# A change to a kernel

A Trainium2 kernel in raw Bass. Each change is traced through the code before it is run; then its result is given, and at the end why.

## The inputs

From the reference program:

~~~python
kernel_name = 'mk_conv_seq_d4_conv_nchw256_r4_36d872'
~~~

The reference program's inputs, by name, type and shape:

~~~text
x: float32 [4, 64, 16, 16]
L0_conv_Wq: float32 [32, 64]
L0_conv_bq: float32 [32]
L0_conv_Wk: float32 [32, 64]
L0_conv_bk: float32 [32]
L0_conv_Wv: float32 [64, 64]
L0_conv_bv: float32 [64]
L1_conv_Wf: float32 [8, 64]
L1_conv_bf: float32 [8]
L1_conv_Wg: float32 [8, 64]
L1_conv_bg: float32 [8]
L1_conv_Wh: float32 [64, 64]
L1_conv_bh: float32 [64]
L1_conv_gamma: float32 [1]
L2_conv_Wq: float32 [64, 64]
L2_conv_Wk: float32 [64, 64]
L2_conv_Wv: float32 [64, 64]
L2_conv_gamma: float32 [1]
L3_conv_gn_w: float32 [64]
L3_conv_gn_b: float32 [64]
L3_conv_qkv_w: float32 [192, 64]
L3_conv_qkv_b: float32 [192]
L3_conv_proj_w: float32 [64, 64]
L3_conv_proj_b: float32 [64]
L3_conv_gproj_w: float32 [64, 64]
L3_conv_gproj_b: float32 [64]
~~~

## The kernel

This version passes the check below. Parts that the changes do not touch are left out, as marked.

~~~python
from contextlib import ExitStack
import numpy as np
import concourse.bass as bass
from concourse import mybir
B, C, N = 4, 64, 256
PAIRS = 2
P = 128
HALF = N // 2
HID0 = 32
HID1 = 8
HEADS, HD = 8, 8
GROUP = 2
# ... lines 13 to 15 left out
K_LOW = (1, 3)
QUAD = 32
MAXROW = KINDS3 * HD
HPG = P // QUAD
EPS = 1e-5
# ... lines 21 to 27 stand in the diff
        "gn_w", "gn_b", "proj_b", "gproj_b"]
def places():
    at, where, spans = 0, {}, []
    for group in GROUPS:
        first = at
# ... lines 33 to 51 left out
def conv_attention_chain(nc: bass.Bass, x: bass.AP, pack: bass.AP, out: bass.AP):
    f32, f32r = mybir.dt.float32, mybir.dt.float32r
    ALU, ACT, AX = mybir.AluOpType, mybir.ActivationFunctionType, mybir.AxisListType
# ... lines 55 to 57 left out
    A_ORDER, BC_ORDER = layer3_bank_items()
    A_ITEM = {item: n for n, item in enumerate(A_ORDER)}
    BC_ITEM = {item: n for n, item in enumerate(BC_ORDER)}
    R = range(PAIRS)
    with ExitStack() as ctx:
        def sb(name, shape, dt=f32):
            return ctx.enter_context(nc.sbuf_tensor(name, shape, dt))
        def pair_sb(name, shape, dt=f32):
            return [sb(f"{name}{p}", shape, dt) for p in R]
        def pair_sem(name):
            return [ctx.enter_context(nc.semaphore(f"{name}{p}")) for p in R]
        W = sb("W", [P, width])
        def w(name):
            a, n = where[name]
            return W[:, a:a + n]
        def col(name):
            a = where["cols"][0] + COLS.index(name)
            return W[:, a:a + 1]
# ... lines 76 to 81 stand in the diff
        V = pair_sb("V", [P, 2, P])
        VS = pair_sb("VS", [P, 2, P])
        M1 = pair_sb("M1", [P, N], f32r)
        F1 = pair_sb("F1", [C, N], f32r)
        G1 = pair_sb("G1", [C, N], f32r)
        NM = [[sb(f"NM{p}{b}", [P, 2]) for b in range(2)] for p in R]
        SUM = [[sb(f"SUM{p}{b}", [P, 2]) for b in range(2)] for p in R]
        RS = [[sb(f"RS{p}{b}", [P, 2]) for b in range(2)] for p in R]
        E = [[sb(f"E{p}{b}", [P, 2, N]) for b in range(2)] for p in R]
        ET = [[sb(f"ET{p}{b}", [P, 2, N]) for b in range(2)] for p in R]
        ST6 = pair_sb("ST6", [P, 6])
        MV = pair_sb("MV", [P, 2])
        GM = pair_sb("GM", [P, 8])
        half_pow = sb("half_pow", [P, 1])
        XN = pair_sb("XN", [P, N])
# ... lines 97 to 99 left out
        QKS = [[sb(f"QKS{p}{i}", [P, 2, N], f32r) for i in range(3)] for p in R]
        KM = [[sb(f"KM{p}{i}", [P, HPG, N], f32r) for i in range(3)] for p in R]
# ... lines 102 to 109 left out
        OT = pair_sb("OT", [P, N])
        Y = pair_sb("Y", [P, N])
        PS = [ctx.enter_context(nc.psum_tensor(f"PS{p}", [P, 2048], f32)) for p in R]
        bank_a = [PS[p][:, 0:512] for p in R]
        bank_b = [PS[p][:, 512:1024] for p in R]
        bank_c = [PS[p][:, 1024:1536] for p in R]
        bank_d = [PS[p][:, 1536:2048] for p in R]
        bank_bc = [PS[p][:, 512:1536] for p in R]
        x_loaded = pair_sem("x_loaded")
        w_loaded = [ctx.enter_context(nc.semaphore(f"w_loaded{g}")) for g in range(len(GROUPS))]
        prep_vector = ctx.enter_context(nc.semaphore("prep_vector"))
# ... lines 121 to 126 stand in the diff
        exps = pair_sem("exps")
        recips = pair_sem("recips")
        divided = pair_sem("divided")
        turned = pair_sem("turned")
        turned_out = pair_sem("turned_out")
        turned_out1 = pair_sem("turned_out1")
        mixed = pair_sem("mixed")
        x_new = pair_sem("x_new")
        stat = pair_sem("stat")
        group_mean, rstd, xn_out, gfeat_made = (pair_sem(n) for n in
                                                ("group_mean", "rstd", "xn_out", "gfeat_made"))
        q_high, q_low, k_high, k_low = (pair_sem(n) for n in ("q_high", "q_low", "k_high", "k_low"))
        a_full, bc_full = pair_sem("a_full"), pair_sem("bc_full")
        maxima3, max_high = pair_sem("maxima3"), pair_sem("max_high")
        max_parts, aug_out = pair_sem("max_parts"), pair_sem("aug_out")
        stack_out, km_out = pair_sem("stack_out"), pair_sem("km_out")
        exps3, mixed3 = pair_sem("exps3"), pair_sem("mixed3")
        o_out, recips3, on_out, ot_out = (pair_sem(n) for n in ("o_out", "recips3", "on_out", "ot_out"))
# ... lines 145 to 161 left out
        def _(pool):
            for p in R:
                pool.memset(Ks[p][:, :, :], 0.0).then_inc(prep_pool, 1)
            for p in R:
                pool.memset(AUGW[p][:, :, :].bitcast(f32), 0.0).then_inc(prep_pool, 1)
                for b in range(2):
                    pool.memset(VA[p][b][:, :, :, :], 0.0).then_inc(prep_pool, 1)
            for k in sel:
                pool.memset(sel[k][:, :, :].bitcast(f32), 0.0).then_inc(prep_pool, 1)
            pool.memset(half_pow[:, :], -0.5).then_inc(prep_pool, 1)
            pool.wait_ge(prep_pool, ZEROED)
            for p in R:
                for b in range(2):
                    pool.memset(VA[p][b][:, :, :, HD:HD + 1], 1.0).then_inc(prep_pool, 1)
            pool.wait_ge(w_loaded[1], 16)
            pool.wait_ge(w_loaded[2], 16)
            pool.tensor_copy(ident_r[:, :], ident).then_inc(prep_pool, 1)
            fold = w("fold").rearrange("p (h d) -> p h d", d=HD)
            for side, low in (("q", Q_LOW), ("k", K_LOW)):
                for kind in range(KINDS3):
# ... lines 182 to 201 stand in the diff
                return t[rows, half * HALF:(half + 1) * HALF]
            def values(p, lhs, weights):
                for half in range(2):
                    mm = pe.matmul(bank_c[p][:, half * P:(half + 1) * P],
                                   lhs[:, half * HALF:(half + 1) * HALF], weights,
                                   start=True, stop=True)
                mm.then_inc(v_made[p], 1)
            def project(layer, p):
                if layer == 0:
                    pe.wait_ge(x_loaded[p], 16)
                    if p == 0:
                        pe.wait_ge(w_loaded[0], 16)
                else:
                    if p == 0:
                        pe.wait_ge(w_loaded[layer], 16)
                    pe.wait_ge(x_new[p], layer)
# ... lines 218 to 254 stand in the diff
                    pe.wait_ge(divided[p], 4)
                else:
                    pe.wait_ge(turned_out[p], layer // 2 + 1)
                    pe.wait_ge(turned_out1[p], layer // 2 + 1)
                lhs, rhs = (VS[p], E[p]) if layer == 1 else (V[p], ET[p])
                for m in range(2):
                    for b in range(2):
                        mm = pe.matmul(bank_c[p][b * C:(b + 1) * C, 0:N],
# ... lines 263 to 295 stand in the diff
                    return
                name, *at = A_ORDER[A_ITEM[item] - 1]
                if name == "score":
                    pe.wait_ge(maxima3[p], HPG * at[0] + at[1] + 1)
                elif name == "aug":
                    pe.wait_ge(aug_out[p], at[0] + 1)
                elif name == "turn":
                    pe.wait_ge(on_out[p], at[0] + 1)
                else:
                    pe.wait_ge(ot_out[p], 1)
# ... lines 306 to 316 left out
            def stacks(s, p):
# ... lines 318 to 320 left out
                if s == 0:
                    pe.wait_ge(prep_pool, PREPARED)
# ... lines 323 to 325 left out
                for i, (side, hi, lo) in enumerate((("q", QH, QL), ("k", KH, KL))):
                    for part, t in (("h", hi), ("l", lo)):
                        lhs = sel[side + part][rows, g * HPG:(g + 1) * HPG, :]
                        mm = pe.matmul(bank_b[p][:, i * N:(i + 1) * N],
                                       lhs.rearrange("c h r -> c (h r)"), t[p][rows, :],
                                       start=(part == "h"), stop=(part == "l"))
# ... lines 332 to 338 stand in the diff
                                   KM[p][s % 3][:, j, :], start=True, stop=True)
                mm.then_inc(a_full[p], 1)
            def max_rows(s, p):
                a_turn(p, ("aug", s))
                pe.wait_ge(max_parts[p], s + 1)
                for half in range(2):
                    mm = pe.matmul(bank_a[p][:, half * HALF:(half + 1) * HALF],
                                   AUGW[p][:, half, :], ident_r[:, :], start=True, stop=True)
                mm.then_inc(a_full[p], 1)
            def score_t(s, two, p):
# ... lines 349 to 370 left out
            def turn3(b, p):
                a_turn(p, ("turn", b))
                pe.wait_ge(o_out[p], b + 1)
                for half in range(2):
                    for g in range(2):
                        i = 2 * half + g
                        tp = pe.transpose(bank_a[p][:, i * P:(i + 1) * P],
                                          OS[p][:, g, half * HALF:(half + 1) * HALF], ident)
                tp.then_inc(a_full[p], 1)
            def back3(p):
                a_turn(p, ("back",))
                pe.wait_ge(on_out[p], 2)
                for half in range(2):
                    tp = pe.transpose(bank_a[p][:, half * HALF:(half + 1) * HALF],
                                      ON[p][:, half, :, :].rearrange("q b c -> q (b c)"), ident)
                tp.then_inc(a_full[p], 1)
            def out3(p):
                a_turn(p, ("out",))
# ... lines 389 to 478 stand in the diff
                act.wait_ge(bc_full[p], BC_ITEM[("stacks", s)] + 1)
                if s >= 3:
                    act.wait_ge(bc_full[p], BC_ITEM[("score_t", s - 3, 1)] + 1)
                act.activation(QKS[p][s % 3][:, 1, :], bank_b[p][:, N:2 * N], ACT.Identity,
                               bias=col("ones_rows")).then_inc(stack_out[p], 1)
                act.activation(QKS[p][s % 3][:, 0, :], bank_b[p][:, 0:N], ACT.Copy)\
                    .then_inc(stack_out[p], 1)
            def exps_t(s, two, p):
                act.wait_ge(bc_full[p], BC_ITEM[("score_t", s, two)] + 1)
                if s >= 2:
                    act.wait_ge(mixed3[p], s - 1)
                act.activation(E3[p][s % 2][two][:, :, :, :].rearrange("k j m q -> k (j m q)"),
                               bank_bc[p][:, :], ACT.Exp, scale=float(HD) ** -0.5)\
                    .then_inc(exps3[p], 1)
            def o_copy(b, p):
# ... lines 494 to 570 stand in the diff
                    .then_inc(turned_out1[p], 1)
            def residual(layer, p):
                dve.wait_ge(mixed[p], layer + 1)
                if layer == 0:
                    dve.tensor_tensor(X[p][:, :], bank_c[p][:, 0:N], X[p][:, :], ALU.add)\
                        .then_inc(x_new[p], 1)
# ... lines 577 to 596 stand in the diff
            def statistics(p):
# ... lines 598 to 631 stand in the diff
                    .then_inc(k_low[p], 1)
            def values3(p):
                dve.wait_ge(v_made[p], 4)
                if p == 0:
                    dve.wait_ge(prep_pool, PREPARED)
                for b in range(2):
                    src = bank_c[p][:, 0:N].rearrange("t (h b e d) -> t h b e d", h=2, b=2, d=HD)
                    bias = w("vb3")[:, 0:C].rearrange("t (e d) -> t e d", d=HD)
                    v = dve.tensor_tensor(VA[p][b][:, :, :, 0:HD], src[:, :, b],
                                          bias.unsqueeze(1).broadcast_to([P, 2, HEADS, HD]), ALU.add)
                v.then_inc(v_out[p], 1)
            def maxima_of(s, j, p):
                dve.wait_ge(a_full[p], A_ITEM[("score", s, j)] + 1)
                dve.tensor_reduce(NM3[p][:, :, j], bank_a[p].rearrange("q (h k) -> q h k", h=2),
                                  AX.X, ALU.max, negate=True).then_inc(maxima3[p], 1)
            def parts_of_maxima(s, p):
                dve.wait_ge(maxima3[p], 4 * s + 4)
                to = AUGW[p][:, :, :].rearrange("q h (j r) -> q h j r", r=QUAD)
                dve.tensor_copy(to[:, :, :, MAXROW], NM3[p][:, :, :]).then_inc(max_high[p], 1)
                dve.wait_ge(max_high[p], s + 1)
                dve.tensor_tensor(to[:, :, :, MAXROW + 1], NM3[p][:, :, :],
                                  to[:, :, :, MAXROW].bitcast(f32), ALU.subtract)\
                    .then_inc(max_parts[p], 1)
            def add_max_rows(s, p):
                dve.wait_ge(a_full[p], A_ITEM[("aug", s)] + 1)
                if s > 0:
                    dve.wait_ge(bc_full[p], BC_ITEM[("score_t", s - 1, 1)] + 1)
                dve.tensor_tensor(QSA[p][:, :], QKS[p][s % 3][:, 0, :].bitcast(f32),
                                  bank_a[p][:, 0:N], ALU.add)\
                    .then_inc(aug_out[p], 1)
            def divide3(b, p):
                item = A_ITEM[("turn", b)]
                dve.wait_ge(a_full[p], item + 1)
                src = bank_a[p].rearrange("q (i j r) -> q i j r", i=4, r=QUAD)
                dve.reciprocal(R3[p][:, :, :], src[:, :, :, HD]).then_inc(recips3[p], 1)
                dve.wait_ge(recips3[p], b + 1)
                for half in range(2):
                    d = dve.tensor_tensor(
                        ON[p][:, half, b, :].rearrange("q (i j d) -> q i j d", i=2, d=HD),
                        src[:, 2 * half:2 * half + 2, :, 0:HD],
# ... lines 672 to 707 stand in the diff
    def put(name, t):
        a, n = where[name]
        pack[:t.shape[0], a:a + t.shape[1]] = t
    def both(name, wt):
# ... lines 712 to 714 left out
    def column(name, v):
# ... lines 716 to 738 left out
    column("bk0", np.tile(np.concatenate([i["L0_conv_bk"], pad]), 2))
# ... lines 740 to 743 left out
    column("bq3", np.tile(qkv_b[0:C], 2))
    column("bk3", np.tile(qkv_b[C:2 * C], 2))
    for name, v in (("gn_w", i["L3_conv_gn_w"]), ("gn_b", i["L3_conv_gn_b"]),
                    ("proj_b", i["L3_conv_proj_b"]), ("gproj_b", i["L3_conv_gproj_b"])):
        column(name, np.tile(v, 2))
    rows = np.arange(P)
    column("low1", np.concatenate([np.isin(rows[:C] // HID1 % KINDS1, Q_LOW),
                                   np.isin(rows[:C] // HID1 % KINDS1, K_LOW)]))
    column("ones_rows", (rows % QUAD == MAXROW) | (rows % QUAD == MAXROW + 1))
# ... lines 753 to 758 stand in the diff
    import concourse.bacc as bacc
    from concourse.bass_utils import run_bass_kernel_spmd
    inputs = {k: np.asarray(v) for k, v in inputs.items()}
    arrays = {"x": np.ascontiguousarray(inputs["x"]), "pack": packed(inputs)}
# ... lines 763 to 768 left out
~~~

## The check

Each version is built for the chip and then run in the instruction-level simulator with its race detector on. The run must end, and the outputs must be finite and agree with the reference within bounds. A version can fail by a data race, a semaphore race, a deadlock, NaN or inf, wrong values, a read of memory that it has not written, or a refusal by the build. The simulator fills memory that was never written with NaN and refuses most reads of bytes that still belong to an earlier tile.

## Change 1, to the kernel above

~~~diff
--- before.py
+++ after.py
@@ -21,7 +21,7 @@
 GROUPS = [
     [("wq0", P), ("wk0", P), ("wv0", P), ("vb0", P), ("cols", 16)],
     [("ident", P), ("w1", P), ("wv1", P), ("vb1", P)],
-    [("wq2", P), ("wk2", P), ("wv2", P), ("fold", C), ("gavg", P), ("heads", HPG)],
+    [("wq2", P), ("wk2", P), ("wv2", P), ("fold", C), ("gavg", P), ("heads", HPG), ("eps", 2)],
     [("wq3", P), ("wk3", P), ("wv3", P), ("vb3", P), ("wg3", P), ("wp3", P)],
 ]
 COLS = ["bq0", "bk0", "b1", "low1", "gamma1", "gamma2", "bq3", "bk3", "ones_rows",
@@ -76,6 +76,7 @@
         ident = w("ident")
         ident_r = sb("ident_r", [P, P], f32r)
         low_bias1 = sb("low_bias1", [P, 1])
+        feature_bias = sb("feature_bias", [P, 2])
         X = pair_sb("X", [P, N])
         Qs = pair_sb("Q", [P, N])
         Ks = pair_sb("K", [P, 2, N])
@@ -121,6 +122,7 @@
         prep_pool = ctx.enter_context(nc.semaphore("prep_pool"))
         q_made, k_made, v_made = pair_sem("q_made"), pair_sem("k_made"), pair_sem("v_made")
         q_out, k_out, v_out = pair_sem("q_out"), pair_sem("k_out"), pair_sem("v_out")
+        k_out1 = pair_sem("k_out1")
         high_out = pair_sem("high_out")
         scores = pair_sem("scores")
         maxima = pair_sem("maxima")
@@ -182,20 +184,30 @@
                     part = side + ("l" if kind in low else "h")
                     pool.tensor_copy(sel[part][:, :, kind * HD:(kind + 1) * HD], fold)\
                         .then_inc(prep_pool, 1)
-            for p in R:
-                pool.wait_ge(stat[p], 5)
+            def group_rstd(p):
+                pool.wait_ge(stat[p], 4)
                 pool.tensor_tensor(GM[p][:, 3:4], GM[p][:, 2:3], half_pow[:, :], ALU.pow)\
                     .then_inc(rstd[p], 1)
-            for s in range(4):
-                for p in R:
-                    pool.wait_ge(stack_out[p], 2 * s + 2)
-                    if s >= 3:
-                        pool.wait_ge(bc_full[p], BC_ITEM[("score_t", s - 3, 1)] + 1)
+            def head_keys(s, p):
+                pool.wait_ge(stack_out[p], 2 * s + 1)
+                if s >= 3:
+                    pool.wait_ge(bc_full[p], BC_ITEM[("score_t", s - 3, 1)] + 1)
+                for two in range(2):
+                    heads = slice(2 * two, 2 * two + 2)
                     pool.tensor_tensor(
-                        KM[p][s % 3][:, :, :],
-                        QKS[p][s % 3][:, 1:2, :].bitcast(f32).broadcast_to([P, HPG, N]),
-                        w("heads").unsqueeze(2).broadcast_to([P, HPG, N]), ALU.mult)\
+                        KM[p][s % 3][:, heads, :],
+                        QKS[p][s % 3][:, 1:2, :].bitcast(f32).broadcast_to([P, 2, N]),
+                        w("heads")[:, heads].unsqueeze(2).broadcast_to([P, 2, N]), ALU.mult)\
                         .then_inc(km_out[p], 1)
+            group_rstd(0)
+            head_keys(0, 0)
+            group_rstd(1)
+            head_keys(1, 0)
+            head_keys(0, 1)
+            for s in range(2, 5):
+                if s < 4:
+                    head_keys(s, 0)
+                head_keys(s - 1, 1)
         @block.tensor
         def _(pe):
             def halves(t, rows, half):
@@ -218,37 +230,37 @@
                 if layer == 1:
                     pe.matmul(bank_a[p][:, 0:N], w("w1"), X[p][:, :], start=True, stop=True)\
                         .then_inc(q_made[p], 1)
-                    values(p, X[p], w("wv1"))
                     return
                 pe.matmul(bank_a[p][:, 0:N], w(f"wq{layer}"), X[p][:, :], start=True, stop=True)\
                     .then_inc(q_made[p], 1)
                 pe.matmul(bank_b[p][:, 0:N], w(f"wk{layer}"), X[p][:, :], start=True, stop=True)\
                     .then_inc(k_made[p], 1)
-                values(p, X[p], w(f"wv{layer}"))
-            def score(layer, p):
+            def score(layer, b, p):
                 pe.wait_ge(q_out[p], layer + 1)
+                if layer != 1:
+                    pe.wait_ge(k_out1[p], layer // 2 + 1)
                 pe.wait_ge(k_out[p], layer + 1)
-                for b, bank in enumerate((bank_a[p], bank_b[p])):
-                    if layer == 1:
-                        rows = slice(b * QUAD, (b + 1) * QUAD)
-                        lhs, rhs = F1[p], G1[p][rows, :]
-                    else:
-                        rows = slice(0, P)
-                        lhs, rhs = Qs[p], Ks[p][:, b, :]
-                    for half in range(2):
-                        mm = pe.matmul(bank[:, half * N:(half + 1) * N], halves(lhs, rows, half),
-                                       rhs, start=True, stop=True)
-                    mm.then_inc(scores[p], 1)
-            def turn(layer, p):
-                for b, bank in enumerate((bank_a[p], bank_b[p])):
-                    pe.wait_ge(divided[p], 2 * layer + b + 1)
-                    if layer == 0 and p == 0 and b == 0:
-                        pe.wait_ge(w_loaded[1], 16)
-                    for m in range(2):
-                        for n in range(2):
-                            tp = pe.transpose(bank[:, m * N + n * HALF:m * N + (n + 1) * HALF],
-                                              E[p][b][:, n, m * HALF:(m + 1) * HALF], ident)
-                    tp.then_inc(turned[p], 1)
+                if layer == 1:
+                    rows = slice(b * QUAD, (b + 1) * QUAD)
+                    lhs, rhs = F1[p], G1[p][rows, :]
+                else:
+                    rows = slice(0, P)
+                    lhs, rhs = Qs[p], Ks[p][:, b, :]
+                bank = (bank_a, bank_b)[b][p]
+                for half in range(2):
+                    mm = pe.matmul(bank[:, half * N:(half + 1) * N], halves(lhs, rows, half),
+                                   rhs, start=True, stop=True)
+                mm.then_inc(scores[p], 1)
+            def turn(layer, b, p):
+                bank = (bank_a, bank_b)[b][p]
+                pe.wait_ge(divided[p], 2 * layer + b + 1)
+                if layer == 0 and p == 0 and b == 0:
+                    pe.wait_ge(w_loaded[1], 16)
+                for m in range(2):
+                    for n in range(2):
+                        tp = pe.transpose(bank[:, m * N + n * HALF:m * N + (n + 1) * HALF],
+                                          E[p][b][:, n, m * HALF:(m + 1) * HALF], ident)
+                tp.then_inc(turned[p], 1)
             def mix(layer, p):
                 pe.wait_ge(v_out[p], layer + 1)
                 if layer == 1:
@@ -263,33 +275,33 @@
                                        lhs[:, m, b * C:(b + 1) * C], rhs[b][:, m, :],
                                        start=(m == 0), stop=(m == 1))
                 mm.then_inc(mixed[p], 1)
-            for layer in range(3):
-                project(layer, 0)
-                if layer > 0:
-                    mix(layer - 1, 1)
-                score(layer, 0)
-                project(layer, 1)
-                if layer != 1:
-                    turn(layer, 0)
-                score(layer, 1)
-                mix(layer, 0)
-                if layer != 1:
-                    turn(layer, 1)
+            def half_layer(layer, p, before, o):
+                project(layer, p)
+                if before in (0, 2):
+                    turn(before, 0, o)
+                values(p, X[p], w(f"wv{layer}"))
+                score(layer, 0, p)
+                if before in (0, 2):
+                    turn(before, 1, o)
+                score(layer, 1, p)
+                if before is not None:
+                    mix(before, o)
             def group_means(p):
                 pe.wait_ge(stat[p], 2)
-                pe.matmul(bank_d[p][:, 0:2], w("gavg"), MV[p][:, :], start=True, stop=True)\
+                pe.matmul(bank_d[p][:, 0:2], w("gavg"), MV[p][:, :], start=True, stop=False)
+                pe.matmul(bank_d[p][:, 0:2], w("gavg"), w("eps"), start=False, stop=True)\
                     .then_inc(group_mean[p], 1)
             def project3(p):
                 if p == 0:
                     pe.wait_ge(w_loaded[3], 16)
                 pe.wait_ge(xn_out[p], 1)
-                pe.matmul(bank_d[p][:, 0:1], w("wg3"), GM[p][:, 6:7], start=True, stop=True)\
-                    .then_inc(gfeat_made[p], 1)
                 pe.matmul(bank_a[p][:, 0:N], w("wq3"), XN[p][:, :], start=True, stop=True)\
                     .then_inc(q_made[p], 1)
                 pe.matmul(bank_b[p][:, 0:N], w("wk3"), XN[p][:, :], start=True, stop=True)\
                     .then_inc(k_made[p], 1)
-                values(p, XN[p], w("wv3"))
+                pe.wait_ge(stat[p], 7)
+                pe.matmul(bank_d[p][:, 0:1], w("wg3"), GM[p][:, 6:7], start=True, stop=True)\
+                    .then_inc(gfeat_made[p], 1)
             def a_turn(p, item):
                 if A_ITEM[item] == 0:
                     pe.wait_ge(q_low[p], 1)
@@ -332,7 +344,8 @@
                 mm.then_inc(bc_full[p], 1)
             def score3(s, j, p):
                 a_turn(p, ("score", s, j))
-                pe.wait_ge(km_out[p], s + 1)
+                pe.wait_ge(km_out[p], 2 * s + j // 2 + 1)
+                pe.wait_ge(stack_out[p], 2 * s + 2)
                 for half in range(2):
                     mm = pe.matmul(bank_a[p][:, half * N:(half + 1) * N],
                                    QKS[p][s % 3][:, 0, half * HALF:(half + 1) * HALF],
@@ -389,90 +402,120 @@
                 pe.wait_ge(ot_out[p], 1)
                 pe.matmul(bank_a[p][:, 0:N], w("wp3"), OT[p][:, :], start=True, stop=True)\
                     .then_inc(a_full[p], 1)
+            half_layer(0, 0, None, 1)
+            half_layer(0, 1, 0, 0)
+            half_layer(1, 0, 0, 1)
+            half_layer(1, 1, 1, 0)
+            half_layer(2, 0, 1, 1)
+            half_layer(2, 1, 2, 0)
+            turn(2, 0, 1)
             group_means(0)
+            turn(2, 1, 1)
+            project3(0)
             mix(2, 1)
-            project3(0)
+            values(0, XN[0], w("wv3"))
+            stacks(0, 0)
+            score3(0, 0, 0)
             group_means(1)
-            stacks(0, 0)
+            score3(0, 1, 0)
+            stacks(1, 0)
             project3(1)
+            values(1, XN[1], w("wv3"))
+            score3(0, 2, 0)
+            score3(0, 3, 0)
             stacks(0, 1)
-            for s in range(5):
-                now, before = s < 4, s > 0
-                for p in R:
-                    if now:
+            max_rows(0, 0)
+            for g in range(1, 6):
+                steps = [(p, g - p) for p in R]
+                if g == 5:
+                    turn3(1, 0)
+                for p, s in steps:
+                    if s < 4:
                         score3(s, 0, p)
-                    if before:
+                    if 1 <= s <= 4:
                         score_t(s - 1, 0, p)
-                for p in R:
-                    if now:
+                for p, s in steps:
+                    if s < 4:
                         score3(s, 1, p)
                     if s < 3:
                         stacks(s + 1, p)
-                for p in R:
-                    if now:
+                if g == 5:
+                    back3(0)
+                for p, s in steps:
+                    if s < 4:
                         score3(s, 2, p)
-                    if before:
+                    if 1 <= s <= 4:
                         score_t(s - 1, 1, p)
-                for p in R:
-                    if now:
+                if g == 5:
+                    out3(0)
+                for p, s in steps:
+                    if s < 4:
                         score3(s, 3, p)
-                    if before:
-                        mix3(s - 1, p, 0)
-                for p in R:
-                    if now:
+                    if 1 <= s <= 4:
+                        mix3(s - 1, 0, p)
+                        mix3(s - 1, 1, p)
+                    if s < 4:
                         max_rows(s, p)
-                    if before:
-                        mix3(s - 1, p, 1)
-                if s == 2:
-                    for p in R:
+                for p, s in steps:
+                    if s == 2:
                         turn3(0, p)
-            for step in (lambda p: turn3(1, p), back3, out3):
-                for p in R:
-                    step(p)
+            turn3(1, 1)
+            back3(1)
+            out3(1)
         @block.scalar
         def _(act):
             def queries(layer, p):
                 if layer == 0 and p == 0:
                     act.wait_ge(prep_vector, 1)
                 act.wait_ge(q_made[p], layer + 1)
+                if layer == 1:
+                    act.activation(M1[p][:, :], bank_a[p][:, 0:N], ACT.Identity,
+                                   bias=low_bias1[:, :], scale=col("low1")).then_inc(high_out[p], 1)
+                    return
+                rows = slice(C, P)
                 if layer == 0:
                     act.activation(Qs[p][:, :], bank_a[p][:, 0:N], ACT.Identity, bias=col("bq0"))\
                         .then_inc(q_out[p], 1)
-                elif layer == 1:
-                    act.activation(M1[p][:, :], bank_a[p][:, 0:N], ACT.Identity,
-                                   bias=low_bias1[:, :], scale=col("low1")).then_inc(high_out[p], 1)
+                    act.wait_ge(k_made[p], 1)
+                    act.wait_ge(prep_pool, p + 1)
+                    act.activation(Ks[p][rows, 1, :], bank_b[p][rows, 0:N], ACT.Identity,
+                                   bias=col("bk0")[rows, :]).then_inc(k_out1[p], 1)
                 else:
                     act.activation(Qs[p][:, :], bank_a[p][:, 0:N], ACT.Copy).then_inc(q_out[p], 1)
-                    act.wait_ge(v_made[p], 3)
-                    act.activation(V[p][:, :, :].rearrange("t h c -> t (h c)"), bank_c[p][:, 0:N],
-                                   ACT.Copy).then_inc(v_out[p], 1)
-            def exponents(layer, p):
-                for b, bank in enumerate((bank_a[p], bank_b[p])):
-                    act.wait_ge(maxima[p], 2 * layer + b + 1)
-                    for half in range(2):
-                        e = act.activation(E[p][b][:, half, :], bank[:, half * N:(half + 1) * N],
-                                           ACT.Exp, bias=NM[p][b][:, half:half + 1],
-                                           accum_out=SUM[p][b][:, half:half + 1])
-                    e.then_inc(exps[p], 1)
+                    act.wait_ge(k_made[p], 2)
+                    act.activation(Ks[p][rows, 1, :], bank_b[p][rows, 0:N], ACT.Copy)\
+                        .then_inc(k_out1[p], 1)
+            def values2(p):
+                act.wait_ge(v_made[p], 3)
+                act.activation(V[p][:, :, :].rearrange("t h c -> t (h c)"), bank_c[p][:, 0:N],
+                               ACT.Copy).then_inc(v_out[p], 1)
+            def exponents(layer, b, p):
+                bank = (bank_a, bank_b)[b][p]
+                act.wait_ge(maxima[p], 2 * layer + b + 1)
+                for half in range(2):
+                    e = act.activation(E[p][b][:, half, :], bank[:, half * N:(half + 1) * N],
+                                       ACT.Exp, bias=NM[p][b][:, half:half + 1],
+                                       accum_out=SUM[p][b][:, half:half + 1])
+                e.then_inc(exps[p], 1)
             def turned_copy(layer, p):
                 act.wait_ge(turned[p], 2 * (layer // 2) + 1)
                 act.activation(ET[p][0][:, :, :].rearrange("m h n -> m (h n)"), bank_a[p][:, :],
                                ACT.Copy).then_inc(turned_out[p], 1)
-            for layer in range(3):
-                queries(layer, 0)
-                exponents(layer, 0)
-                queries(layer, 1)
-                if layer != 1:
-                    turned_copy(layer, 0)
-                exponents(layer, 1)
-                if layer != 1:
-                    turned_copy(layer, 1)
+            def half_layer(layer, p, before, o):
+                if before is not None:
+                    exponents(before, 1, o)
+                queries(layer, p)
+                if before in (0, 2):
+                    turned_copy(before, o)
+                if layer == 2:
+                    values2(p)
+                exponents(layer, 0, p)
             def high_parts(p):
                 act.wait_ge(q_made[p], 4)
                 act.activation(QH[p][:, :], bank_a[p][:, 0:N], ACT.Identity, bias=col("bq3"))\
                     .then_inc(q_high[p], 1)
                 act.wait_ge(k_made[p], 3)
-                act.wait_ge(stat[p], 11)
+                act.wait_ge(stat[p], 8)
                 act.activation(KH[p][:, :], bank_b[p][:, 0:N], ACT.Identity, bias=GM[p][:, 2:3])\
                     .then_inc(k_high[p], 1)
             def stack_copy(s, p):
@@ -494,77 +537,90 @@
                 act.wait_ge(mixed3[p], 2 * (b + 1))
                 act.activation(OS[p][:, :, :].rearrange("r g n -> r (g n)"), bank_d[p][:, :],
                                ACT.Copy).then_inc(o_out[p], 1)
-            for p in R:
-                high_parts(p)
-                stack_copy(0, p)
-            for s in range(5):
-                for p in R:
-                    if s > 0:
+            def ot_copy(p):
+                act.wait_ge(a_full[p], A_ITEM[("back",)] + 1)
+                act.activation(OT[p][:, :], bank_a[p][:, 0:N], ACT.Copy).then_inc(ot_out[p], 1)
+            act.preload_act_table(ACT.Exp)
+            half_layer(0, 0, None, 1)
+            half_layer(0, 1, 0, 0)
+            half_layer(1, 0, 0, 1)
+            half_layer(1, 1, 1, 0)
+            half_layer(2, 0, 1, 1)
+            half_layer(2, 1, 2, 0)
+            exponents(2, 1, 1)
+            turned_copy(2, 1)
+            high_parts(0)
+            stack_copy(0, 0)
+            stack_copy(1, 0)
+            high_parts(1)
+            stack_copy(0, 1)
+            for g in range(1, 6):
+                steps = [(p, g - p) for p in R]
+                for p, s in steps:
+                    if 1 <= s <= 4:
                         exps_t(s - 1, 0, p)
-                for p in R:
+                for p, s in steps:
                     if s < 3:
                         stack_copy(s + 1, p)
-                for p in R:
-                    if s > 0:
+                if g == 5:
+                    ot_copy(0)
+                for p, s in steps:
+                    if 1 <= s <= 4:
                         exps_t(s - 1, 1, p)
-                if s in (2, 4):
-                    for p in R:
+                for p, s in steps:
+                    if s in (2, 4):
                         o_copy(s // 2 - 1, p)
-            for p in R:
-                act.wait_ge(a_full[p], A_ITEM[("back",)] + 1)
-                act.activation(OT[p][:, :], bank_a[p][:, 0:N], ACT.Copy).then_inc(ot_out[p], 1)
+            ot_copy(1)
         @block.vector
         def _(dve):
             dve.wait_ge(w_loaded[0], 16)
             dve.tensor_tensor(low_bias1[:, :], col("b1"), col("low1"), ALU.mult)\
                 .then_inc(prep_vector, 1)
-            def keys_and_values(layer, p):
+            for i, name in enumerate(("bk3", "proj_b")):
+                dve.scalar_tensor_tensor(feature_bias[:, i:i + 1], col("gproj_b"), 0.1, col(name),
+                                         ALU.mult, ALU.add).then_inc(prep_vector, 1)
+            def keys(layer, p):
                 if layer == 1:
                     dve.wait_ge(high_out[p], 1)
                     for dst, rows, done in ((F1, slice(0, C), q_out), (G1, slice(C, P), k_out)):
                         dve.scalar_tensor_tensor(dst[p][:, :], bank_a[p][rows, 0:N],
                                                  col("b1")[rows, :], M1[p][rows, :].bitcast(f32),
                                                  ALU.add, ALU.subtract).then_inc(done[p], 1)
+                    return
+                dve.wait_ge(k_made[p], layer // 2 + 1)
+                rows = slice(0, C)
+                if layer == 0:
+                    dve.wait_ge(prep_pool, p + 1)
+                    dve.tensor_scalar(Ks[p][rows, 0, :], bank_b[p][rows, 0:N],
+                                      col("bk0")[rows, :], None, ALU.add).then_inc(k_out[p], 1)
                 else:
-                    dve.wait_ge(k_made[p], layer // 2 + 1)
-                    if layer == 0:
-                        dve.wait_ge(prep_pool, p + 1)
-                    for b in range(2):
-                        rows = slice(b * C, (b + 1) * C)
-                        if layer == 0:
-                            k = dve.tensor_scalar(Ks[p][rows, b, :], bank_b[p][rows, 0:N],
-                                                  col("bk0")[rows, :], None, ALU.add)
-                        else:
-                            k = dve.tensor_copy(Ks[p][rows, b, :], bank_b[p][rows, 0:N])
-                    k.then_inc(k_out[p], 1)
-                if layer < 2:
-                    dve.wait_ge(v_made[p], layer + 1)
-                    bias = w(f"vb{layer}").unsqueeze(1).broadcast_to([P, 2, P])
-                    dve.tensor_tensor(V[p][:, :, :], bank_c[p][:, 0:N].rearrange(
-                        "t (h c) -> t h c", h=2), bias, ALU.add).then_inc(v_out[p], 1)
-            def row_maxima(layer, p):
-                for b, bank in enumerate((bank_a[p], bank_b[p])):
-                    i = 2 * layer + b
-                    dve.wait_ge(scores[p], i + 1)
-                    dve.tensor_reduce(NM[p][b][:, :], bank.rearrange("r (h c) -> r h c", h=2), AX.X,
-                                      ALU.max, negate=True).then_inc(maxima[p], 1)
-            def divide(layer, p):
-                for b in range(2):
-                    i = 2 * layer + b
-                    dve.wait_ge(exps[p], i + 1)
-                    dve.reciprocal(RS[p][b][:, :], SUM[p][b][:, :]).then_inc(recips[p], 1)
-                    dve.wait_ge(recips[p], i + 1)
-                    if layer == 1:
-                        cols = slice(b * C, (b + 1) * C)
-                        dve.wait_ge(v_out[p], 2)
-                        dve.tensor_tensor(VS[p][:, :, cols], V[p][:, :, cols],
-                                          RS[p][b][:, :].unsqueeze(2).broadcast_to([P, 2, C]),
-                                          ALU.mult).then_inc(divided[p], 1)
-                    else:
-                        for half in range(2):
-                            d = dve.tensor_scalar(E[p][b][:, half, :], E[p][b][:, half, :],
-                                                  RS[p][b][:, half:half + 1], None, ALU.mult)
-                        d.then_inc(divided[p], 1)
+                    dve.tensor_copy(Ks[p][rows, 0, :], bank_b[p][rows, 0:N]).then_inc(k_out[p], 1)
+            def add_value_bias(layer, p):
+                dve.wait_ge(v_made[p], layer + 1)
+                bias = w(f"vb{layer}").unsqueeze(1).broadcast_to([P, 2, P])
+                dve.tensor_tensor(V[p][:, :, :], bank_c[p][:, 0:N].rearrange(
+                    "t (h c) -> t h c", h=2), bias, ALU.add).then_inc(v_out[p], 1)
+            def row_maxima(layer, b, p):
+                bank = (bank_a, bank_b)[b][p]
+                dve.wait_ge(scores[p], 2 * layer + b + 1)
+                dve.tensor_reduce(NM[p][b][:, :], bank.rearrange("r (h c) -> r h c", h=2), AX.X,
+                                  ALU.max, negate=True).then_inc(maxima[p], 1)
+            def divide(layer, b, p):
+                i = 2 * layer + b
+                dve.wait_ge(exps[p], i + 1)
+                dve.reciprocal(RS[p][b][:, :], SUM[p][b][:, :]).then_inc(recips[p], 1)
+                dve.wait_ge(recips[p], i + 1)
+                if layer == 1:
+                    cols = slice(b * C, (b + 1) * C)
+                    dve.wait_ge(v_out[p], 2)
+                    dve.tensor_tensor(VS[p][:, :, cols], V[p][:, :, cols],
+                                      RS[p][b][:, :].unsqueeze(2).broadcast_to([P, 2, C]),
+                                      ALU.mult).then_inc(divided[p], 1)
+                else:
+                    for half in range(2):
+                        d = dve.tensor_scalar(E[p][b][:, half, :], E[p][b][:, half, :],
+                                              RS[p][b][:, half:half + 1], None, ALU.mult)
+                    d.then_inc(divided[p], 1)
             def turned_copy(layer, p):
                 dve.wait_ge(turned[p], 2 * (layer // 2) + 2)
                 dve.tensor_copy(ET[p][1][:, :, :].rearrange("m h n -> m (h n)"), bank_b[p][:, :])\
@@ -577,20 +633,20 @@
                 else:
                     dve.scalar_tensor_tensor(X[p][:, :], bank_c[p][:, 0:N], col(f"gamma{layer}"),
                                              X[p][:, :], ALU.mult, ALU.add).then_inc(x_new[p], 1)
-            for layer in range(3):
-                keys_and_values(layer, 0)
-                if layer > 0:
-                    residual(layer - 1, 1)
-                row_maxima(layer, 0)
-                divide(layer, 0)
-                keys_and_values(layer, 1)
-                row_maxima(layer, 1)
-                if layer != 1:
-                    turned_copy(layer, 0)
-                residual(layer, 0)
-                divide(layer, 1)
-                if layer != 1:
-                    turned_copy(layer, 1)
+            def half_layer(layer, p, before, o):
+                if before is not None:
+                    divide(before, 0, o)
+                keys(layer, p)
+                if before is not None:
+                    divide(before, 1, o)
+                if layer < 2:
+                    add_value_bias(layer, p)
+                if before in (0, 2):
+                    turned_copy(before, o)
+                row_maxima(layer, 0, p)
+                row_maxima(layer, 1, p)
+                if before is not None:
+                    residual(before, o)
             def small(p, n, ins):
                 ins.then_inc(stat[p], 1)
                 dve.wait_ge(stat[p], n)
@@ -598,34 +654,38 @@
                 dve.wait_ge(x_new[p], 3)
                 small(p, 1, dve.bn_stats(ST6[p][:, :], X[p][:, :]))
                 small(p, 2, dve.bn_aggr(MV[p][:, :], ST6[p][:, :]))
+            def group_variance(p):
+                m = GM[p]
+                dve.wait_ge(group_mean[p], 1)
+                small(p, 3, dve.tensor_tensor(m[:, 0:1], MV[p][:, 0:1], bank_d[p][:, 0:1],
+                                              ALU.subtract))
+                small(p, 4, dve.scalar_tensor_tensor(m[:, 2:3], m[:, 0:1], m[:, 0:1],
+                                                     bank_d[p][:, 1:2], ALU.mult, ALU.add))
             def normalise(p):
                 m = GM[p]
-                dve.wait_ge(group_mean[p], 1)
-                small(p, 3, dve.tensor_tensor(m[:, 0:1], bank_d[p][:, 0:1], MV[p][:, 0:1],
-                                              ALU.subtract))
-                small(p, 4, dve.tensor_tensor(m[:, 1:2], m[:, 0:1], m[:, 0:1], ALU.mult))
-                small(p, 5, dve.scalar_tensor_tensor(m[:, 2:3], bank_d[p][:, 1:2], EPS, m[:, 1:2],
-                                                     ALU.add, ALU.add))
                 dve.wait_ge(rstd[p], 1)
-                small(p, 6, dve.tensor_tensor(m[:, 4:5], m[:, 3:4], col("gn_w"), ALU.mult))
-                small(p, 7, dve.tensor_tensor(m[:, 7:8], bank_d[p][:, 0:1], m[:, 4:5], ALU.mult))
-                small(p, 8, dve.tensor_tensor(m[:, 5:6], col("gn_b"), m[:, 7:8], ALU.subtract))
-                small(p, 9, dve.scalar_tensor_tensor(m[:, 6:7], MV[p][:, 0:1], m[:, 4:5],
-                                                     m[:, 5:6], ALU.mult, ALU.add))
-                dve.tensor_scalar(XN[p][:, :], X[p][:, :], m[:, 4:5], m[:, 5:6], ALU.mult, ALU.add)\
-                    .then_inc(xn_out[p], 1)
+                small(p, 5, dve.tensor_tensor(m[:, 4:5], m[:, 3:4], col("gn_w"), ALU.mult))
+                small(p, 6, dve.scalar_tensor_tensor(m[:, 5:6], bank_d[p][:, 0:1], m[:, 4:5],
+                                                     col("gn_b"), ALU.mult, ALU.subtract))
+                dve.tensor_scalar(XN[p][:, :], X[p][:, :], m[:, 4:5], m[:, 5:6], ALU.mult,
+                                  ALU.subtract).then_inc(xn_out[p], 1)
+                dve.scalar_tensor_tensor(m[:, 6:7], MV[p][:, 0:1], m[:, 4:5], m[:, 5:6],
+                                         ALU.mult, ALU.subtract).then_inc(stat[p], 1)
             def global_feature(p):
                 m = GM[p]
                 dve.wait_ge(gfeat_made[p], 1)
-                small(p, 10, dve.tensor_scalar(m[:, 0:1], bank_d[p][:, 0:1], col("gproj_b"), 0.1,
-                                               ALU.add, ALU.mult))
-                small(p, 11, dve.tensor_tensor(m[:, 2:3], m[:, 0:1], col("bk3"), ALU.add))
-                small(p, 12, dve.tensor_tensor(m[:, 1:2], m[:, 0:1], col("proj_b"), ALU.add))
-            def low_parts(p):
+                if p == 0:
+                    dve.wait_ge(prep_vector, 3)
+                for column, i in ((2, 0), (1, 1)):
+                    dve.scalar_tensor_tensor(m[:, column:column + 1], bank_d[p][:, 0:1], 0.1,
+                                             feature_bias[:, i:i + 1], ALU.mult, ALU.add)\
+                        .then_inc(stat[p], 1)
+            def low_queries(p):
                 dve.wait_ge(q_high[p], 1)
                 dve.scalar_tensor_tensor(QL[p][:, :], bank_a[p][:, 0:N], col("bq3"),
                                          QH[p][:, :].bitcast(f32), ALU.add, ALU.subtract)\
                     .then_inc(q_low[p], 1)
+            def low_keys(p):
                 dve.wait_ge(k_high[p], 1)
                 dve.scalar_tensor_tensor(KL[p][:, :], bank_b[p][:, 0:N], GM[p][:, 2:3],
                                          KH[p][:, :].bitcast(f32), ALU.add, ALU.subtract)\
@@ -672,36 +732,62 @@
                         R3[p][:, 2 * half:2 * half + 2, :].unsqueeze(3).broadcast_to([P, 2, HPG, HD]),
                         ALU.mult)
                 d.then_inc(on_out[p], 1)
-            statistics(0)
-            residual(2, 1)
-            normalise(0)
-            statistics(1)
-            global_feature(0)
-            low_parts(0)
-            values3(0)
-            normalise(1)
-            global_feature(1)
-            low_parts(1)
-            values3(1)
-            for s in range(4):
-                for j in range(HPG - 1):
-                    for p in R:
-                        maxima_of(s, j, p)
-                maxima_of(s, HPG - 1, 0)
-                parts_of_maxima(s, 0)
-                maxima_of(s, HPG - 1, 1)
-                parts_of_maxima(s, 1)
-                for p in R:
-                    add_max_rows(s, p)
-                if s == 2:
-                    for p in R:
-                        divide3(0, p)
-            for p in R:
-                divide3(1, p)
-            for p in R:
+            def result(p):
                 dve.wait_ge(a_full[p], A_ITEM[("out",)] + 1)
                 dve.scalar_tensor_tensor(Y[p][:, :], bank_a[p][:, 0:N], GM[p][:, 1:2], X[p][:, :],
                                          ALU.add, ALU.add).then_inc(y_out[p], 1)
+            half_layer(0, 0, None, 1)
+            half_layer(0, 1, 0, 0)
+            half_layer(1, 0, 0, 1)
+            half_layer(1, 1, 1, 0)
+            half_layer(2, 0, 1, 1)
+            half_layer(2, 1, 2, 0)
+            statistics(0)
+            divide(2, 0, 1)
+            group_variance(0)
+            divide(2, 1, 1)
+            normalise(0)
+            turned_copy(2, 1)
+            global_feature(0)
+            low_queries(0)
+            low_keys(0)
+            residual(2, 1)
+            values3(0)
+            statistics(1)
+            maxima_of(0, 0, 0)
+            group_variance(1)
+            maxima_of(0, 1, 0)
+            normalise(1)
+            global_feature(1)
+            low_queries(1)
+            maxima_of(0, 2, 0)
+            low_keys(1)
+            maxima_of(0, 3, 0)
+            parts_of_maxima(0, 0)
+            values3(1)
+            add_max_rows(0, 0)
+            for g in range(1, 6):
+                steps = [(p, g - p) for p in R]
+                if g == 5:
+                    divide3(1, 0)
+                for j in range(HPG - 1):
+                    for p, s in steps:
+                        if s < 4:
+                            maxima_of(s, j, p)
+                for p, s in steps:
+                    if s < 4:
+                        maxima_of(s, HPG - 1, p)
+                        parts_of_maxima(s, p)
+                for p, s in steps:
+                    if s < 4:
+                        add_max_rows(s, p)
+                for p, s in steps:
+                    if s == 2:
+                        divide3(0, p)
+                if g == 5:
+                    result(0)
+            divide3(1, 1)
+            result(1)
 def packed(i):
     where, _, width = places()
     pack = np.zeros((P, width), np.float32)
@@ -753,6 +839,7 @@
     put("heads", rows[:, None] // QUAD == np.arange(HPG))
     put("ident", np.eye(P))
     put("fold", np.eye(C)[rows % C])
+    put("eps", np.tile([0.0, EPS], (P, 1)))
     put("gavg", (rows[:, None] // GROUP == rows[None, :] // GROUP) / GROUP)
     return pack
 def kernel(**inputs):
~~~

### Trace

1. The diff, in order.
- `GROUPS[2]` gains `("eps", 2)`, and `feature_bias` [P,2] and `k_out1` are new.
- Pool: `group_rstd` waits on `stat` 4. `head_keys` writes KM in two halves, so `km_out` rises by two per s. Its order is restaggered.
- PE: `score` and `turn` are split per b, and `half_layer` gives a new order. `group_means` gains an eps matmul, `project3` moves gfeat after q and k, `score3` has new waits, and pair 1 runs one stage behind. `mix3` calls change from `(s-1, p, 0)` to `(s-1, 0, p)`.
- ACT: it writes the upper half of Ks, `values2` is separate, `high_parts` waits on `stat` 8, a table preload is added, and the order is staggered.
- DVE: new `feature_bias`, `keys`, shorter statistics, staggered order.
- Host: `put("eps", ...)`.

2. eps. Each gavg column has two rows of 1/2, so gavg times [0, EPS] adds [0, EPS]. The pair `start=True, stop=False` then `start=False, stop=True` writes the same two columns of bank_d, so the second accumulates. The W columns arrive with group 2, and layer 2's `w_loaded[2]` wait on PE precedes. Closed.

3. Statistics algebra. m0 = mean − gmean, squared, so the sign is free. m2 = m0² + avg var + EPS. m5 = gmean·m4 − gn_b, XN = X·m4 − m5 and m6 = mean·m4 − m5 all match the old forms. The feature is 0.1·d + (0.1·gproj_b + bk3), equal to 0.1(d + gproj_b) + bk3, and likewise for proj_b. `feature_bias` is written after `w_loaded[0]` and read after `prep_vector` 3.

4. stat counts. 1 and 2 are bn, 3 and 4 variance, 5 and 6 normalise, 7 is m6, 8 is GM column 2, 9 is column 1. Pool's pow waits 4, PE's gfeat waits 7, ACT's KH waits 8. Is bank_d column 0 overwritten under a reader? Its last DVE reader is stat 6, before 7. Column 1 is read by `result` with no wait for 9, but `result` waits on a_full, which descends from `q_low`, a later DVE increment on a strict FIFO engine. That covers it.

5. Ks halves. DVE writes rows 0:64 of slot 0 and ACT rows 64:128 of slot 1. Both read bank_b at once, but in different quadrants; the Trainium skill's PSUM page says different quadrants of a bank may be accessed together. Both wait `prep_pool` p+1. `score` waits `k_out1` 1 at layer 0 and 2 at layer 2, plus `k_out` 1 and 3. Bank_a and bank_b are rewritten only after these.

6. Pair 0, layer 0, then `half_layer(0,1,0,0)`. PE: project(0,1), turn(0,0,0) on divided0 ≥ 1, values(1), score(0,0,1), turn(0,1,0) on divided0 ≥ 2, score(0,1,1), mix(0,0). ACT: exponents(0,1,0), queries(0,1), turned_copy, exponents(0,0,1). DVE: divide 0, keys, divide 1, value bias, turned_copy on turned 2, maxima, residual. Every wait is fed by an earlier item on its engine; no cycle.

7. Middle trip `half_layer(1,1,1,0)`: divide(1,0,0) waits v_out0 ≥ 2, already incremented in the previous half. mix(1,0) waits divided0 ≥ 4. project(2,0) waits x_new0 ≥ 2, covering bank_c, and the divided wait covers exponent reads of a and b. `values2` overwrites V after v_made 3, which follows mix(1,p), hence the VS reads of V.

8. Last halves and bridge. PE: turn(2,0,1), group_means(0), turn(2,1,1), project3(0), mix(2,1), values(0). DVE: statistics(0), divide(2,0,1), variance(0), divide(2,1,1), normalise(0), turned_copy(2,1), feature(0), low parts, residual(2,1). project3 needs xn_out0 and stat 7, both before turned_copy, and mix(2,1) then gets `turned_out1` 2. Does Pool block? head_keys(0,0) precedes group_rstd(1), so score3(0,0,0) feeds maxima_of(0,0,0), which precedes variance(1). group_means(1) needs stat1 = 2, issued before that maximum. Runs through.

9. Layer 3 keys. km_out for s=0 is 1 then 2; score j=0,1 needs 1, j=2,3 needs 2; at s=3 the needs are 7 and 8. Pool now waits only the first stack copy (slot 1, the K side), and PE's added `stack_out` 2s+2 covers slot 0. DVE's QKS read follows a_full for aug, after those PE waits. Pool order (0,0),(1,0),(0,1),(2,0),(1,1),(3,0),(2,1),(3,1) gives all eight. Reusing slot 0 at s=3 waits score_t(0,1).

10. Order per pair in banks. Bank_a: scores 0..3, aug, with turn after aug of s=2, as before. Bank_b/c: stacks 0, stacks 1, score_t(0,0), stacks 2, score_t(0,1), as before. In g=5, pair 0 does turn3(1), back3, out3 between pair 1's score_t(3,0) and score_t(3,1). ACT has ot_copy(0) between the matching exps, and DVE has divide3(1,0), then result(0). o_copy(1,0) ran in g=4. No cycle.

11. Is the `mix3` argument swap sound? Its definition is in lines left out and is unchanged. Under (s, part, p), the old loops made the same four calls, pair 0's parts first, and the new ones are right; this order also matches `score_t(s, two, p)` and `exps_t(s, two, p)`. Under (s, p, part) the new calls would ask pair 1 for a stage not yet exponentiated and block. The printed lines do not decide it; every neighbour puts p last, favouring the first reading.

12. `act.preload_act_table(ACT.Exp)` precedes all activations and touches no tile; its builder rule is not printed, and the Trainium skill does not say.

13. Weighing: no printed access is left unordered, and counts agree. The riskiest new access is the split KM read in `score3`, closed by `km_out` 2s + j//2 + 1 with `stack_out` 2s + 2. The remaining doubt is the unseen `mix3` signature, which would give a hang. The forecast is a pass.

Verdict before the run: it passes the check (chance of passing: 77 in 100).

### Result

The version passed the check.

## Why change 1 passed

A near version failed with a data race:

~~~text
RaceCondition: Single-core race (core 0)
READ(QKS00) without proper synchronization with prior op WRITE(QKS00) which is Activation instruction #44, but this READ is only synchronized with Activation instructions through #43.
Prior Instruction I-813 : ACT Activation out=[dt.float32r@QKS00_set:[[512, 128], [1, 256]]] in=[dt.float32@PS0_set+512:[[2048, 128], [1, 256]], 0, 1, 0] func=ActivationFunctionType.Copy  update:S[stack_out0]++1
[cut]
~~~

From that version to this one:

~~~diff
--- before.py
+++ after.py
@@ -346,4 +346,5 @@
                 a_turn(p, ("score", s, j))
                 pe.wait_ge(km_out[p], 2 * s + j // 2 + 1)
+                pe.wait_ge(stack_out[p], 2 * s + 2)
                 for half in range(2):
                     mm = pe.matmul(bank_a[p][:, half * N:(half + 1) * N],
~~~

`stack_copy` makes two increments of `stack_out` per stage. The first follows the K side, `QKS[p][s % 3][:, 1, :]`, and the second follows the Q side, slot 0.

Before the change, Pool waited for `2 * s + 2`, so `km_out` vouched for both copies. `head_keys` now waits only for `2 * s + 1`, because it reads slot 1 alone. `km_out` therefore no longer proves that slot 0 is written, yet `score3` takes its stationary operand from `QKS[p][s % 3][:, 0, ...]`. The added `pe.wait_ge(stack_out[p], 2 * s + 2)` restores that order. For s=0 it needs 2, and for s=3 it needs 8.

The near version lacks only that line. Its message names a write to QKS00 from PS0+512, 256 wide, with function Copy and an update of `stack_out0`. That is the second copy, Activation #44. The read was ordered only through #43, likely the first copy, whose increment Pool had awaited. The reader is cut from the message; it is likely the first `score3` matmul of pair 0.

The rule comes from the code and the message: a wait does not cover a write that its engine makes after the last increment the wait needs. DVE's later read of slot 0 in `add_max_rows` follows `a_full`, which PE raises after those waits.

The trace in hindsight. The forecast was right. Step 9 decided it: Pool "now waits only the first stack copy", and `stack_out` 2s+2 covers slot 0; step 13 names the same pair.

Step 10 is false in "pair 0 does turn3(1), back3, out3 between pair 1's score_t(3,0) and score_t(3,1)". In g=5, `turn3(1, 0)` comes before `score_t(3,0)` of pair 1, only `back3(0)` lies between the two, and `out3(0)` comes after `score_t(3,1)`. The conclusion of no cycle stands, since the run ended.

Step 11 rested on the left-out `mix3` signature, and step 12 on an unprinted rule for `preload_act_table`. The pass settles both doubts for this build and simulator: the calls neither hang nor give wrong values, and the build accepts the preload. The chip was not run.

To carry over. When a helper engine's wait is lowered to the one copy it reads, check each consumer that relied on that helper's semaphore for the other copy, and find the wait, its own or one it follows through another semaphore, that covers that copy.
